# A change to a kernel

A Trainium2 kernel in raw Bass. Each change is traced through the code before it is run; then its result is given, and at the end why.

## The inputs

From the reference program:

~~~python
kernel_name = 'mk_decoder_postln_d1_seqx_r8_706f54'
~~~

The reference program's inputs, by name, type and shape:

~~~text
x: float32 [4, 512, 128]
ctx_1024: float32 [4, 77, 128]
L0_attn_W_in: float32 [642, 128]
L0_attn_conv_w: float32 [384, 1, 4]
L0_attn_conv_b: float32 [384]
L0_attn_A_log: float32 [2]
L0_attn_dt_bias: float32 [2]
L0_attn_D_skip: float32 [2]
L0_attn_W_out: float32 [128, 256]
L0_xattn_Wq: float32 [128, 128]
L0_xattn_bq: float32 [128]
L0_xattn_Wk: float32 [128, 128]
L0_xattn_bk: float32 [128]
L0_xattn_Wv: float32 [128, 128]
L0_xattn_bv: float32 [128]
L0_xattn_Wo: float32 [128, 128]
L0_xattn_bo: float32 [128]
L0_ffn_router_w: float32 [8, 128]
L0_ffn_w1: float32 [8, 256, 128]
L0_ffn_v1: float32 [8, 256, 128]
L0_ffn_w2: float32 [8, 256, 128]
~~~

## The kernel

This version passes the check below. Parts that the changes do not touch are left out, as marked.

~~~python
from contextlib import ExitStack
import numpy as np
import concourse.bass as bass
from concourse import mybir
F32 = mybir.dt.float32
F32R = mybir.dt.float32r
U32 = mybir.dt.uint32
ALU = mybir.AluOpType
ACT = mybir.ActivationFunctionType
AX = mybir.AxisListType
P = 128
NB, L, D = 4, 512, 128
NT = L // P
NS = 64
NC = 3
TAPS = 4
NH = 2
HA, DH, G, J = 16, 8, 4, 4
S = 77
E, FC = 8, 2
U = E * FC
EPS = 1e-5
UNDERFLOW = -110.0
LOG_TERMS = 8
SCALE = float(DH) ** -0.5
CW, CB, ALOG, DTB, DSK, BQ, BK, BV = 0, 12, 15, 17, 19, 21, 25, 29
NSMALL = 30
IDENT, TRI, LAST, ONES, MQ, MK, KEEP, IND, SELC, IOTA = 0, 128, 256, 384, 512, 513, 514, 515, 531, 539
NCST = 547
WZ, WX, WDT = 0, 256, 640
# ... lines 31 to 48 left out
def decoder_kernel(nc, x_feat, x_tok, ctx_feat, small, cst, bo_row, w_in, w_out, wq, wk, wv, wo,
                   router, w1, v1, w2, out):
    with ExitStack() as ctx:
        def sb(name, shape, dt=F32):
            return ctx.enter_context(nc.sbuf_tensor(name, shape, dt))
        def sem(name):
            return ctx.enter_context(nc.semaphore(name))
# ... lines 56 to 75 left out
        ones = con[:, ONES:ONES + P]
        cwh = sb("cwh", [P, NC * TAPS + NC])
        sel = sb("sel", [P, HA + E], F32R)
        aexp = sb("aexp", [P, NH])
        dtx = sb("dtx", [P, 5, NB * NT * NH])
        dta = sb("dta", [P, NB * NT * NH])
        sc = sb("sc", [P, NB, 4, NT * NH])
        kc = sb("kc", [P, NB, G, S], F32R)
        vc = sb("vc", [S, NB, D])
        half = sb("half", [P, NT])
        kst = sb("kst", [P, HA, S], F32R)
        vst = sb("vst", [P, HA, 32])
        scb = sb("scb", [P, 4, NT * NH])
        xt = sb("xt", [P, NT, D])
        raw = sb("raw", [P, NC, TAPS - 1 + L])
        acc = sb("acc", [P, NC, L])
        xs = sb("xs", [P, NC, L])
        gz = sb("gz", [P, NH, L])
        dd = sb("dd", [P, NH, L])
        bw = sb("bw", [P, NH, NT - 1, NS])
        st = sb("st", [NS, NH, NT - 1, D])
# ... lines 97 to 131 left out
        gm = x2c = rsum
        q32 = dd
        x1bo = res[0]
        def xtok(h, c):
            return raw[:, h, TAPS - 1 + c * P:TAPS - 1 + (c + 1) * P]
        F = [ctx.enter_context(nc.psum_tensor(f"front{i}", [P, 512], F32)) for i in range(4)]
        M = [ctx.enter_context(nc.psum_tensor(f"moe{i}", [P, 512], F32)) for i in range(3)]
        Y = ctx.enter_context(nc.psum_tensor("moe_y", [P, 512], F32))
        ld_x, ld_tok, ld_late, ld_ctx, ld_w, ld_c, ld_moe = (sem(n) for n in (
            "ld_x", "ld_tok", "ld_late", "ld_ctx", "ld_w", "ld_c", "ld_moe"))
        c_low, stored = sem("c_low"), sem("stored")
        su = {n: sem(f"su_{n}") for n in (
            "high", "low", "taps", "dt_p", "dt_x", "dt_neg", "dt_exp", "log1p", "dt", "dta", "aexp",
            "cs_p", "cs", "end_p", "end_d", "end_exp", "end_w", "total", "key_p", "key32", "keyH",
            "keyS", "key_in", "val_p", "val_in", "zero", "sel", "moeH", "moeL", "half")}
        counts = dict(
            proj=5, csb=2, xtT=2, btT=1, gdot=1, upd=2, ydot=2, wout_d=1, x1T=1, qdot=4, tsc=16,
            mT=1, ksc=HA, pv=4, wo_d=1, x2T=1, logit=1, ab=2 * U, w2d=U,
            raw_c=3, tap0=3, tanh_c=3, tanh_z=2, ecs_r=2, dec=2, xtok_r=2, x1h=1, q32_r=4, mt_r=1,
            prob=HA, attb_r=1, x2h=1, x2c_r=1, lexp=1, tanh_m=U, ye_r=E,
            conv=9, xs_r=3, gz_r=2, dd_r=8, bw_r=6, gm_r=1, m_r=8, s_r=6, y1_r=2,
            res0=1, res1=1, stat0=4, stat1=4, stat2=4, mv0=4, mv1=4, mv2=4,
            norm0=4, norm1=4, norm2=4, x1l=1, qh_r=4, qst_r=4, tmax=16, msplit=3,
            att_r=1, rs_r=1, x2l=1, lgv=10, topv=16, moe_u=U, moe_h=U,
            scb_r=1, copies=8, csd_r=2, yg_r=2, bo_r=1, eps0=1, eps1=1, eps2=1, rstd0=1, rstd1=1, rstd2=1,
            yadd=E,
        )
        done = {n: sem(n) for n in counts}
        def reach(eng, name, b, k, alone=False):
            if k <= 0:
                return
            v = counts[name] * b + k
            if not isinstance(v, int):
                if alone:
                    v = eng.to_reg(v)
                    eng.wait_ge(ld_c, 32)
                eng.wait_ge(done[name], v)
            elif v > 0:
                eng.wait_ge(done[name], v)
        def row(b):
            return bass.ds(b * L, L)
        block = ctx.enter_context(nc.Block())
        LAST_TAP = (2, 0, 1)
        AT_CONV, AT_SCAN, AT_GATE, AT_NORM1, AT_QUERY, AT_MAX, AT_SCORE, AT_SUM = (
            range(0, 2), range(2, 4), range(4, 5), range(5, 7), range(7, 8), range(8, 10), range(10, 14),
            range(14, 16))
        @block.sync
        def _(sp):
            sp.dma_start(win, w_in).then_inc(ld_w, 16)
            sp.dma_start(con[:, :], cst).then_inc(ld_c, 16)
            sp.dma_start(sm[:, :], small).then_inc(ld_c, 16)
            sp.dma_start(xf[:, :], x_feat).then_inc(ld_x, 16)
            sp.dma_start(cx, ctx_feat).then_inc(ld_ctx, 16)
            sp.dma_start(wqk[:, 1, :], wk).then_inc(ld_ctx, 16)
            sp.dma_start(wqk[:, 0, :], wq).then_inc(ld_ctx, 16)
            sp.dma_start(wvs[:, :], wv).then_inc(ld_ctx, 16)
            sp.dma_start(wout[:, :, :], w_out).then_inc(ld_late, 16)
            sp.dma_start(bo[:, :], bo_row).then_inc(ld_late, 16)
            sp.dma_start(wos[:, :], wo).then_inc(ld_late, 16)
            sp.dma_start(wr[:, :], router).then_inc(ld_late, 16)
            sp.dma_start(w1s[:, 0, :], w1).then_inc(ld_moe, 16)
            sp.dma_start(w1s[:, 1, :], v1).then_inc(ld_moe, 16)
            sp.dma_start(w2s[:, :, :], w2).then_inc(ld_moe, 16)
            def load_tokens(b):
                reach(sp, "res0", b - 1, 1)
                sp.dma_start(xt[:, :, :], x_tok[:, b, :, :]).then_inc(ld_tok, 16)
            def lower_c(b):
                reach(sp, "csd_r", b - 1, 2)
                reach(sp, "gdot", b - 1, 1)
                reach(sp, "xs_r", b, 1)
                sp.dma_start(clow[:, :], xs[NS:P, 2, :]).then_inc(c_low, 16)
            def store(b):
                reach(sp, "norm2", b, 4)
                sp.dma_start(out[:, b, :, :], res[2][:, :, :]).then_inc(stored, 16)
            load_tokens(0)
            lower_c(0)
            with sp.Fori(1, NB) as b:
                load_tokens(b)
                lower_c(b)
                store(b - 1)
                total = sp.to_reg(16 * b)
                sp.wait_ge(ld_c, 32)
                sp.wait_ge(stored, total)
            store(NB - 1)
            sp.wait_ge(stored, 16 * NB)
        @block.tensor
        def _(pe):
            def split3(o, wH, wL, xH, xL, signal):
                pe.matmul(o, wH, xH, start=True, stop=False)
                pe.matmul(o, wH, xL, start=False, stop=False)
                pe.matmul(o, wL, xH, start=False, stop=True).then_inc(signal, 1)
            def setup():
                pe.wait_ge(ld_x, 16)
                pe.wait_ge(ld_w, 16)
                for t in range(NB * NT):
                    mm = pe.matmul(F[0][:, NH * t:NH * t + NH], xf[:, t * P:(t + 1) * P],
                                   win[:, WDT:WDT + NH], start=True, stop=True)
                mm.then_inc(su["dt_p"], 1)
                pe.wait_ge(ld_c, 32)
                pe.wait_ge(su["dta"], 2)
                pe.matmul(F[1][:, 0:NB * NT * NH], tri, dta[:, :], start=True, stop=True).then_inc(su["cs_p"], 1)
                pe.wait_ge(su["cs"], 1)
                pe.matmul(F[2][:, 0:NB * NT * NH].rearrange("p (b c) -> p b c", b=NB), last,
                          sc[:, :, 0, :], start=True, stop=True).then_inc(su["end_p"], 1)
                pe.wait_ge(su["high"], 6)
                pe.wait_ge(su["low"], 6)
                pe.wait_ge(su["end_d"], 1)
                pe.wait_ge(su["total"], 1)
                for g in range(G):
                    split3(F[g][:, 0:NB * S], wkH[:, g * P:(g + 1) * P], wkL[:, g * P:(g + 1) * P],
                           cxH, cxL, su["key_p"])
                for b in range(NB):
                    mm = pe.matmul(M[0][0:S, b * D:(b + 1) * D], cx[:, b * S:(b + 1) * S], wvs[:, :],
                                   start=True, stop=True)
                mm.then_inc(su["val_p"], 1)
# ... lines 247 to 274 left out
            def experts_end(m):
                down(m, U - 2)
                down(m, U - 1)
            def units(m, which):
                if m is not None:
                    for u in which:
                        unit(m, u)
# ... lines 282 to 286 left out
            def front(b, m):
                def project(bank, col):
                    split3(F[bank][:, :], winH[:, col:col + P], winL[:, col:col + P],
                           xfH[:, row(b)], xfL[:, row(b)], done["proj"])
# ... lines 291 to 293 left out
                for h in range(NH):
                    reach(pe, "tap0", b, 1 + h)
                    for c in range(NT):
                        col = scb[:, 0, NH * c + h:NH * c + h + 1]
                        mm = pe.matmul(F[1 + h][:, c * P:(c + 1) * P], col.to_broadcast([P, P]), ident,
                                       start=True, stop=True)
                    mm.then_inc(done["csb"], 1)
                if m is not None:
                    columns(m)
# ... lines 303 to 308 left out
                for h in range(NH):
                    reach(pe, "xs_r", b, h + 2)
                    reach(pe, "gz_r", b, h + 1)
                    for c in range(NT):
                        mm = pe.transpose(F[(3, 0)[h]][:, c * P:(c + 1) * P], xs[:, h, c * P:(c + 1) * P], ident)
                    mm.then_inc(done["xtT"], 1)
                reach(pe, "dd_r", b, 4, alone=True)
                reach(pe, "ecs_r", b, 1, alone=True)
                for c in range(NT - 1):
                    mm = pe.transpose(F[1][:, c * NS:(c + 1) * NS], xs[0:NS, 2, c * P:(c + 1) * P], ident[0:NS, 0:NS])
                mm.then_inc(done["btT"], 1)
                pe.wait_ge(c_low, 16 * (b + 1))
                reach(pe, "dd_r", b, 8)
                reach(pe, "ecs_r", b, 2)
                for c in range(NT):
                    mm = pe.matmul(F[2][:, c * P:(c + 1) * P], xs[0:NS, 2, c * P:(c + 1) * P],
                                   clow[:, c * P:(c + 1) * P], start=True, stop=True)
                mm.then_inc(done["gdot"], 1)
                units(m, AT_SCAN)
                reach(pe, "bw_r", b, 6)
                reach(pe, "xtok_r", b, 2)
                for h in range(NH):
                    for c in range(NT - 1):
                        mm = pe.matmul(F[(1, 3)[h]][0:NS, c * P:(c + 1) * P], bw[:, h, c, :],
                                       xtok(h, c), start=True, stop=True)
                    mm.then_inc(done["upd"], 1)
                for h in range(NH):
                    reach(pe, "m_r", b, 4 * h + 4)
                    reach(pe, "csd_r", b, h + 1)
                    for c in range(NT):
                        o = F[(0, 2)[h]][:, c * P:(c + 1) * P]
                        mm = pe.matmul(o, xtok(h, c), dd[:, h, c * P:(c + 1) * P],
                                       start=True, stop=(c == 0))
                        if c:
                            reach(pe, "s_r", b, NH * c if c < NT - 1 else 6)
# ... lines 344 to 347 left out
                reach(pe, "yg_r", b, 2)
                for t in range(NT):
                    for h in range(NH):
                        mm = pe.matmul(F[1][:, t * D:(t + 1) * D], y1[:, h, t * P:(t + 1) * P],
                                       wout[:, h, :], start=(h == 0), stop=(h == NH - 1))
                mm.then_inc(done["wout_d"], 1)
                units(m, AT_NORM1)
                reach(pe, "norm0", b, 4)
                for t in range(NT):
                    mm = pe.transpose(F[3][:, t * P:(t + 1) * P], x1[:, t, :], ident)
                mm.then_inc(done["x1T"], 1)
                reach(pe, "x1h", b, 1)
                reach(pe, "x1l", b, 1)
                for g in range(G):
# ... lines 362 to 365 left out
                for i in range(NT * G):
# ... lines 367 to 373 left out
                    pe.matmul(F[g][:, 0:J * S], qst[:, g, t * P:(t + 1) * P],
                              kst[:, J * g:J * g + J, :].rearrange("p j s -> p (j s)"),
                              start=True, stop=True).then_inc(done["tsc"], 1)
                reach(pe, "msplit", b, 3)
                for t in range(NT):
# ... lines 379 to 382 left out
                def scores(h):
                    i = h % 2
                    reach(pe, "prob", b, h - 1)
                    pe.matmul(F[i][0:S, :], kst[:, h, :], qst[:, h // J, :], start=True, stop=False)
                    pe.matmul(F[i][0:S, :], sel[:, h:h + 1].to_broadcast([P, S]), mt[:, :],
                              start=False, stop=True).then_inc(done["ksc"], 1)
                def values(g):
                    reach(pe, "prob", b, J * g + J)
                    if g == 0:
                        reach(pe, "copies", b, 8)
                    for o, w in ((F[2], lambda h: vst[:, h, :]), (F[3], lambda h: ones[:, 32 * g:32 * g + 32])):
                        for j in range(J):
                            mm = pe.matmul(o[32 * j:32 * j + 32, :], w(J * g + j), pr[:, g % 2, j, :],
                                           start=(g == 0), stop=(g == G - 1))
                    mm.then_inc(done["pv"], 1)
                for h in range(HA):
                    scores(h)
                    g, j = divmod(h, J)
                    if j == 1:
                        units(m, AT_SCORE[g:g + 1])
                        if g:
                            values(g - 1)
                values(G - 1)
                units(m, AT_SUM)
                if m is not None:
                    experts_end(m)
                reach(pe, "attb_r", b, 1)
                for t in range(NT):
                    mm = pe.matmul(F[0][:, t * D:(t + 1) * D], att[:, t * P:(t + 1) * P], wos[:, :],
                                   start=True, stop=True)
                mm.then_inc(done["wo_d"], 1)
            setup()
            pe.wait_ge(su["key32"], G)
            pe.wait_ge(ld_late, 64)
            pe.wait_ge(su["zero"], 5)
# ... lines 418 to 431 left out
        def _(act):
            def setup():
                act.wait_ge(ld_w, 16)
                act.activation(winH[:, WZ:WX], win[:, WZ:WX], ACT.Copy, scale=0.5).then_inc(su["high"], 1)
                act.activation(winH[:, WX:WDT], win[:, WX:WDT], ACT.Copy).then_inc(su["high"], 1)
                act.wait_ge(ld_x, 16)
                act.activation(xfH[:, :], xf[:, :], ACT.Copy).then_inc(su["high"], 1)
                act.wait_ge(ld_c, 32)
                act.activation(aexp[:, :], sm[:, ALOG:ALOG + NH], ACT.Exp).then_inc(su["aexp"], 1)
                act.wait_ge(su["dt_neg"], 1)
                act.activation(dtx[:, 1, :], dtx[:, 1, :], ACT.Exp).then_inc(su["dt_exp"], 1)
                act.wait_ge(su["end_d"], 1)
                act.activation(sc[:, :, 2, :], sc[:, :, 2, :], ACT.Exp).then_inc(su["end_exp"], 1)
                act.wait_ge(su["end_p"], 1)
                act.activation(sc[:, :, 3, :], F[2][:, 0:NB * NT * NH].rearrange("p (b c) -> p b c", b=NB),
                               ACT.Exp).then_inc(su["total"], 1)
                act.wait_ge(ld_ctx, 64)
                act.activation(cxH, cx, ACT.Copy).then_inc(su["high"], 1)
                act.activation(wkH, wqk[:, 1, :], ACT.Copy).then_inc(su["high"], 1)
                act.activation(wqH[:, :], wqk[:, 0, :], ACT.Copy).then_inc(su["high"], 1)
                for g in range(G):
                    act.wait_ge(su["key_p"], g + 1)
                    if g:
                        act.wait_ge(su["keyS"], g)
                    act.activation(k32, F[g][:, 0:NB * S], ACT.Identity,
                                   bias=sm[:, BK + g:BK + g + 1]).then_inc(su["key32"], 1)
                act.wait_ge(su["taps"], 1)
            def setup_experts():
                act.wait_ge(ld_moe, 48)
                act.activation(w1H[:, 0, :], w1s[:, 0, :], ACT.Copy, scale=0.5).then_inc(su["moeH"], 1)
                act.activation(w1H[:, 1, :], w1s[:, 1, :], ACT.Copy).then_inc(su["moeH"], 1)
            def expert_out(m, e):
# ... lines 464 to 476 left out
            def units(m, which):
                if m is not None:
                    for u in which:
                        unit(m, u)
            def experts_end(m):
                expert_out(m, E - 2)
                expert_out(m, E - 1)
            def columns(m):
                reach(act, "x2T", m, 1)
                act.activation(x2H[:, :], F[0][:, :], ACT.Copy).then_inc(done["x2h"], 1)
                act.copy(x2c[:, :], F[0][:, :]).then_inc(done["x2c_r"], 1)
            def router(m):
                reach(act, "lgv", m, 2)
                act.activation(lg[:, 1, :, :], lg[:, 0, :, :], ACT.Exp).then_inc(done["lexp"], 1)
            def front(b, m):
                for i in range(NC):
                    reach(act, "proj", b, i + 1)
                    reach(act, "conv", b - 1, 9)
                    act.activation(raw[:, i, TAPS - 1:], F[1 + i][:, :], ACT.Copy).then_inc(done["raw_c"], 1)
                    reach(act, "xs_r", b - 1, 3)
                    act.activation(acc[:, i, :], F[1 + i][:, :], ACT.Identity,
                                   bias=cwh[:, NC * TAPS + i:NC * TAPS + i + 1],
                                   scale=cwh[:, TAPS * i + 3:TAPS * i + 4]).then_inc(done["tap0"], 1)
                for h in range(NH):
                    reach(act, "csb", b, h + 1)
                    reach(act, "csd_r", b - 1, 2)
                    act.activation(ecs[:, h, :], F[1 + h][0:NS, :], ACT.Exp).then_inc(done["ecs_r"], 1)
                if m is not None:
                    columns(m)
                for h in range(NH):
                    reach(act, "proj", b, 4 + h)
                    reach(act, "gz_r", b - 1, 2)
                    act.activation(gz[:, h, :], F[(3, 0)[h]][:, :], ACT.Tanh).then_inc(done["tanh_z"], 1)
                units(m, AT_CONV[0:1])
                if m is not None:
                    router(m)
                for k, i in enumerate(LAST_TAP):
                    reach(act, "conv", b, 7 + k)
                    act.activation(xs[:, i, :], acc[:, i, :], ACT.Tanh).then_inc(done["tanh_c"], 1)
                units(m, AT_CONV[1:])
                for h in range(NH):
                    reach(act, "dd_r", b, 4 * h + 4)
                    act.activation(dd[:, h, :], dd[:, h, :], ACT.Exp).then_inc(done["dec"], 1)
                for h in range(NH):
                    reach(act, "xtT", b, h + 1)
                    act.copy(raw[:, h, TAPS - 1:], F[(3, 0)[h]][:, :]).then_inc(done["xtok_r"], 1)
                units(m, AT_SCAN)
                units(m, AT_GATE)
                units(m, AT_NORM1)
                reach(act, "x1T", b, 1)
                act.activation(x1H[:, :], F[3][:, :], ACT.Copy).then_inc(done["x1h"], 1)
                for g in range(G):
                    reach(act, "qdot", b, g + 1)
                    reach(act, "qst_r", b, g - 1)
                    act.activation(q32[:, g % 2, :], F[g][:, :], ACT.Identity,
                                   bias=sm[:, BQ + g:BQ + g + 1]).then_inc(done["q32_r"], 1)
                units(m, AT_QUERY)
                units(m, AT_MAX)
                reach(act, "mT", b, 1)
                act.activation(mt[0:2 * HA, :], F[0][0:2 * HA, :], ACT.Copy).then_inc(done["mt_r"], 1)
                for h in range(HA):
                    g, j = divmod(h, J)
                    reach(act, "ksc", b, h + 1)
                    if g >= 2 and j == 0:
                        reach(act, "pv", b, g - 1)
                    act.activation(pr[0:S, g % 2, j, :], F[h % 2][0:S, :], ACT.Exp, scale=SCALE).then_inc(done["prob"], 1)
                    if j == 1:
                        units(m, AT_SCORE[g:g + 1])
                units(m, AT_SUM)
                if m is not None:
                    experts_end(m)
                reach(act, "att_r", b, 1)
                act.activation(att[:, :], att[:, :], ACT.Identity, bias=sm[:, BV:BV + 1]).then_inc(done["attb_r"], 1)
            setup()
            setup_experts()
# ... lines 552 to 560 left out
        def _(dve):
            def f32(ap):
                return ap.bitcast(F32)
            def over(ap, n):
                return ap.unsqueeze(1).broadcast_to([ap.shape[0], n, ap.shape[1]])
# ... lines 566 to 582 left out
            def setup():
                dve.wait_ge(ld_c, 32)
                dve.tensor_scalar(cwh[:, :], sm[:, CW:CW + NC * TAPS + NC], 0.5, None, ALU.mult).then_inc(su["taps"], 1)
                dve.wait_ge(su["high"], 2)
                dve.scalar_tensor_tensor(winL[:, WZ:WX], win[:, WZ:WX], 0.5, f32(winH[:, WZ:WX]),
                                         ALU.mult, ALU.subtract).then_inc(su["low"], 1)
                dve.tensor_tensor(winL[:, WX:WDT], win[:, WX:WDT], f32(winH[:, WX:WDT]), ALU.subtract).then_inc(su["low"], 1)
                dve.wait_ge(su["dt_p"], 1)
                dve.tensor_tensor(dtx[:, 0, :].rearrange("p (t h) -> p t h", h=NH),
                                  F[0][:, 0:NB * NT * NH].rearrange("p (t h) -> p t h", h=NH),
                                  over(sm[:, DTB:DTB + NH], NB * NT), ALU.add).then_inc(su["dt_x"], 1)
                dve.wait_ge(su["dt_x"], 1)
                dve.scalar_tensor_tensor(dtx[:, 1, :], dtx[:, 0, :], -1.0, dtx[:, 0, :], ALU.mult, ALU.min).then_inc(su["dt_neg"], 1)
                dve.wait_ge(su["high"], 3)
                dve.tensor_tensor(xfL[:, :], xf[:, :], f32(xfH[:, :]), ALU.subtract).then_inc(su["low"], 1)
                log1p()
                dve.scalar_tensor_tensor(sc[:, :, 1, :], dtx[:, 0, :].rearrange("p (b c) -> p b c", b=NB), 0.0,
                                         dtx[:, 1, :].rearrange("p (b c) -> p b c", b=NB),
                                         ALU.max, ALU.add).then_inc(su["dt"], 1)
                dve.wait_ge(su["dt"], 1)
                dve.wait_ge(su["aexp"], 1)
                for b in range(NB):
                    i = dve.scalar_tensor_tensor(
                        dta[:, b * NT * NH:(b + 1) * NT * NH].rearrange("p (t h) -> p t h", h=NH),
                        sc[:, b, 1, :].rearrange("p (t h) -> p t h", h=NH), -1.0, over(aexp[:, :], NT),
                        ALU.mult, ALU.mult)
                i.then_inc(su["dta"], 1)
                dve.wait_ge(su["dta"], 1)
                dve.tensor_scalar(dta[:, :], dta[:, :], UNDERFLOW, None, ALU.max).then_inc(su["dta"], 1)
                dve.wait_ge(su["cs_p"], 1)
                dve.tensor_copy(sc[:, :, 0, :], F[1][:, 0:NB * NT * NH].rearrange("p (b c) -> p b c", b=NB)).then_inc(su["cs"], 1)
                dve.wait_ge(su["cs"], 1)
                dve.wait_ge(su["end_p"], 1)
                dve.tensor_tensor(sc[:, :, 2, :], F[2][:, 0:NB * NT * NH].rearrange("p (b c) -> p b c", b=NB),
                                  sc[:, :, 0, :], ALU.subtract).then_inc(su["end_d"], 1)
                dve.wait_ge(su["end_exp"], 1)
                dve.tensor_tensor(sc[:, :, 2, :], sc[:, :, 2, :], sc[:, :, 1, :], ALU.mult).then_inc(su["end_w"], 1)
                dve.wait_ge(su["high"], 6)
                dve.tensor_tensor(cxL, cx, f32(cxH), ALU.subtract).then_inc(su["low"], 1)
                dve.tensor_tensor(wkL, wqk[:, 1, :], f32(wkH), ALU.subtract).then_inc(su["low"], 1)
                dve.tensor_tensor(wqL[:, :], wqk[:, 0, :], f32(wqH[:, :]), ALU.subtract).then_inc(su["low"], 1)
                for g in range(G):
                    dve.wait_ge(su["key32"], g + 1)
                    if g:
                        dve.wait_ge(su["key_in"], g)
                    dve.tensor_copy(kH, k32).then_inc(su["keyH"], 1)
                    dve.wait_ge(su["keyH"], g + 1)
                    dve.scalar_tensor_tensor(kst0, f32(kH), con[:, MK:MK + 1], k32,
                                             ALU.mult, ALU.add).then_inc(su["keyS"], 1)
                    dve.wait_ge(su["keyS"], g + 1)
                    dve.tensor_scalar(kc[:, :, g, :], kst0.rearrange("p (b s) -> p b s", b=NB),
                                      con[:, KEEP:KEEP + 1], None, ALU.mult).then_inc(su["key_in"], 1)
                dve.wait_ge(su["val_p"], 1)
                dve.tensor_copy(vc[:, :, :], M[0][0:S, :].rearrange("p (b d) -> p b d", b=NB)).then_inc(su["val_in"], 1)
# ... lines 637 to 645 left out
            def units(m, which):
                if m is not None:
                    for u in which:
                        unit(m, u)
            def statistics(k, b):
                if k == 2:
                    reach(dve, "yadd", b, E)
                else:
                    reach(dve, f"res{k}", b, 1)
                for t in range(NT):
                    dve.bn_stats(bst[:, k, t, :], res[k][:, t, :]).then_inc(done[f"stat{k}"], 1)
                for t in range(NT):
                    reach(dve, f"stat{k}", b, t + 1, alone=True)
                    dve.bn_aggr(mv[:, k, t, :], bst[:, k, t, :]).then_inc(done[f"mv{k}"], 1)
            def normalise(k, b, out):
                reach(dve, f"mv{k}", b, NT)
                reach(dve, f"rstd{k}", b, 1)
                for t in range(NT):
                    dve.tensor_scalar(out[:, t, :], res[k][:, t, :], mv[:, k, t, 0:1], rstd[:, k, 1, t:t + 1],
                                      ALU.subtract, ALU.mult).then_inc(done[f"norm{k}"], 1)
            def front(b, m):
                if m is not None:
                    add_attention(m)
                for s, k in enumerate((2, 1, 0)):
# ... lines 670 to 674 left out
                    for i in range(NC) if s < 2 else LAST_TAP:
# ... lines 676 to 679 left out
                        dve.scalar_tensor_tensor(acc[:, i, :], raw[:, i, k:k + L], cwh[:, TAPS * i + k:TAPS * i + k + 1],
                                                 acc[:, i, :], ALU.mult, ALU.add).then_inc(done["conv"], 1)
                for h in range(NH):
                    reach(dve, "tanh_z", b, h + 1)
                    dve.scalar_tensor_tensor(gz[:, h, :], gz[:, h, :], 1.0, F[(3, 0)[h]][:, :],
                                             ALU.add, ALU.mult).then_inc(done["gz_r"], 1)
                units(m, AT_CONV[0:1])
                reach(dve, "scb_r", b, 1)
                for h in range(NH):
                    reach(dve, "csb", b, h + 1)
                    reach(dve, "ecs_r", b, h + 1)
                    for c in range(NT):
                        dve.tensor_scalar(dd[:, h, c * P:(c + 1) * P], F[1 + h][:, c * P:(c + 1) * P],
                                          scb[:, 0, NH * c + h:NH * c + h + 1], 0.0,
                                          ALU.subtract, ALU.min).then_inc(done["dd_r"], 1)
                if not isinstance(b, int):
                    dve.wait_ge(c_low, 16 * b)
                units(m, AT_CONV[1:2])
                for k, i in enumerate(LAST_TAP):
                    reach(dve, "tanh_c", b, k + 1)
                    dve.scalar_tensor_tensor(xs[:, i, :], xs[:, i, :], 1.0, acc[:, i, :],
                                             ALU.add, ALU.mult).then_inc(done["xs_r"], 1)
                if m is not None:
                    router(m)
                reach(dve, "btT", b, 1)
                for h in range(NH):
                    for c in range(NT - 1):
                        dve.tensor_scalar(bw[:, h, c, :], F[1][:, c * NS:(c + 1) * NS],
                                          scb[:, 2, NH * c + h:NH * c + h + 1], None, ALU.mult).then_inc(done["bw_r"], 1)
                reach(dve, "gdot", b, 1)
                dve.tensor_tensor(gm[:, :].rearrange("p (c q) -> p c q", c=NT),
                                  F[2][:, :].rearrange("p (c q) -> p c q", c=NT), over(tri, NT),
                                  ALU.mult).then_inc(done["gm_r"], 1)
                units(m, AT_SCAN)
                reach(dve, "gm_r", b, 1)
                for h in range(NH):
                    reach(dve, "dec", b, h + 1)
                    for c in range(NT):
                        q = slice(c * P, (c + 1) * P)
                        dve.scalar_tensor_tensor(dd[:, h, q], dd[:, h, q], scb[:, 1, NH * c + h:NH * c + h + 1],
                                                 gm[:, q], ALU.mult, ALU.mult).then_inc(done["m_r"], 1)
                for c in range(NT - 1):
                    for h in range(NH):
                        new = F[(1, 3)[h]][0:NS, c * P:(c + 1) * P]
                        if c == 0:
                            reach(dve, "upd", b, h + 1)
                            i = dve.tensor_copy(st[:, h, 0, :], new)
                        else:
                            reach(dve, "s_r", b, NH * (c - 1) + h + 1)
                            i = dve.scalar_tensor_tensor(st[:, h, c, :], st[:, h, c - 1, :],
                                                         scb[0:NS, 3, NH * c + h:NH * c + h + 1], new,
                                                         ALU.mult, ALU.add)
                        i.then_inc(done["s_r"], 1)
                for h in range(NH):
                    reach(dve, "ydot", b, h + 1)
                    dve.scalar_tensor_tensor(y1[:, h, :], xs[:, h, :], sm[:, DSK + h:DSK + h + 1],
                                             F[(0, 2)[h]][:, :], ALU.mult, ALU.add).then_inc(done["y1_r"], 1)
                units(m, AT_GATE)
                reach(dve, "wout_d", b, 1)
                dve.wait_ge(ld_tok, 16 * (b + 1))
                dve.tensor_tensor(res[0][:, :, :], F[1][:, :].rearrange("p (t d) -> p t d", t=NT),
                                  xt[:, :, :], ALU.add).then_inc(done["res0"], 1)
                statistics(0, b)
                units(m, AT_NORM1)
                normalise(0, b, x1)
                reach(dve, "x1h", b, 1)
                dve.tensor_tensor(x1L[:, :], F[3][:, :], f32(x1H[:, :]), ALU.subtract).then_inc(done["x1l"], 1)
                for g in range(G):
                    reach(dve, "q32_r", b, g + 1)
                    dve.tensor_copy(qst[:, g, :], q32[:, g % 2, :]).then_inc(done["qh_r"], 1)
                    reach(dve, "qh_r", b, g + 1)
                    dve.scalar_tensor_tensor(qst[:, g, :], f32(qst[:, g, :]), con[:, MQ:MQ + 1], q32[:, g % 2, :],
# ... lines 752 to 763 left out
                dve.tensor_copy(smHL[:, :, 0, :], f32(smH[:, :, :])).then_inc(done["msplit"], 1)
                dve.tensor_tensor(smHL[:, :, 1, :], smax[:, :, :], f32(smH[:, :, :]), ALU.subtract).then_inc(done["msplit"], 1)
                units(m, AT_MAX[1:])
                units(m, AT_SCORE)
                reach(dve, "pv", b, G)
                dve.reciprocal(rsum[:, :], F[3][:, :]).then_inc(done["rs_r"], 1)
                units(m, AT_SUM)
                reach(dve, "rs_r", b, 1)
                dve.tensor_tensor(att[:, :], F[2][:, :], rsum[:, :], ALU.mult).then_inc(done["att_r"], 1)
                if m is not None:
                    statistics(2, m)
            def add_attention(b):
                reach(dve, "wo_d", b, 1)
# ... lines 777 to 780 left out
            def low_columns(b):
                reach(dve, "x2h", b, 1)
                reach(dve, "x2c_r", b, 1)
                dve.tensor_tensor(x2L[:, :], F[0][:, :], f32(x2H[:, :]), ALU.subtract).then_inc(done["x2l"], 1)
            def per_expert(ap):
                return ap.unsqueeze(2).broadcast_to([P, NT, E])
            def router_logits(b):
# ... lines 788 to 790 left out
                reach(dve, "lgv", b, 1)
                dve.tensor_tensor(lg[:, 0, :, :], logits, per_expert(lmx[:, 0, :]), ALU.subtract).then_inc(done["lgv"], 1)
            def router(b):
                step = [2]
                def then(i, alone=False):
                    i.then_inc(done["lgv"], 1)
                    step[0] += 1
                    reach(dve, "lgv", b, step[0], alone)
                reach(dve, "lexp", b, 1)
                then(dve.tensor_reduce(lmx[:, 1, :], lg[:, 1, :, :], AX.X, ALU.add))
                then(dve.reciprocal(lmx[:, 2, :], lmx[:, 1, :]))
                then(dve.tensor_tensor(lg[:, 2, :, :], lg[:, 1, :, :], per_expert(lmx[:, 2, :]), ALU.mult), alone=True)
                for t in range(NT):
                    dve.max(top[:, t, :], lg[:, 2, t, :]).then_inc(done["topv"], 1)
                for t in range(NT):
                    reach(dve, "topv", b, t + 1, alone=True)
                    dve.max_index(topi[:, t, :], top[:, t, :], lg[:, 2, t, :]).then_inc(done["topv"], 1)
                reach(dve, "topv", b, 2 * NT)
                then(dve.tensor_copy(topf[:, :, :], topi[:, :, :]))
                then(dve.tensor_tensor(lmx[:, 1, :], top[:, :, 0], top[:, :, 1], ALU.add))
                then(dve.reciprocal(lmx[:, 3, :], lmx[:, 1, :]))
                iota = con[:, IOTA:IOTA + E]
                for t in range(NT):
                    dve.tensor_scalar(lg[:, 3, t, :], iota, topf[:, t, 0:1], None, ALU.is_equal).then_inc(done["topv"], 1)
                for t in range(NT):
                    reach(dve, "topv", b, 2 * NT + t + 1)
                    dve.scalar_tensor_tensor(lg[:, 3, t, :], iota, topf[:, t, 1:2], lg[:, 3, t, :],
                                             ALU.is_equal, ALU.add).then_inc(done["topv"], 1)
                reach(dve, "topv", b, 4 * NT)
                then(dve.tensor_tensor(lg[:, 4, :, :], lg[:, 2, :, :], lg[:, 3, :, :], ALU.mult))
                then(dve.tensor_tensor(lg[:, 5, :, :], lg[:, 4, :, :], per_expert(lmx[:, 3, :]), ALU.mult))
# ... lines 822 to 834 left out
        def _(pool):
            def setup():
                pool.memset(half[:, :], -0.5).then_inc(su["half"], 1)
                pool.memset(raw[:, :, 0:TAPS - 1], 0.0).then_inc(su["zero"], 1)
                pool.memset(kst[:, :, :].bitcast(F32), 0.0).then_inc(su["zero"], 1)
                pool.memset(vst[:, :, :], 0.0).then_inc(su["zero"], 1)
                pool.memset(mt[:, :].bitcast(F32), 0.0).then_inc(su["zero"], 1)
                pool.wait_ge(su["zero"], 4)
                pool.memset(pr[64:P, :, :, :], 0.0).then_inc(su["zero"], 1)
                pool.wait_ge(su["zero"], 5)
                pool.wait_ge(ld_c, 32)
                pool.tensor_copy(sel[:, :], con[:, IND:IND + HA + E]).then_inc(su["sel"], 1)
            def setup_experts():
                pool.wait_ge(su["moeH"], 1)
                pool.tensor_scalar(w1s[:, 0, :], w1s[:, 0, :], 0.5, None, ALU.mult).then_inc(su["half"], 1)
                pool.wait_ge(su["half"], 2)
                pool.tensor_tensor(w1L[:, 0, :], w1s[:, 0, :], w1H[:, 0, :].bitcast(F32), ALU.subtract).then_inc(su["moeL"], 1)
                pool.wait_ge(su["moeH"], 2)
                pool.tensor_tensor(w1L[:, 1, :], w1s[:, 1, :], w1H[:, 1, :].bitcast(F32), ALU.subtract).then_inc(su["moeL"], 1)
            def expert_add(m, e):
                reach(pool, "yadd", m, e)
# ... lines 856 to 860 left out
                pool.tensor_tensor(res[2][:, :, :], ye[:, e % 2, :].rearrange("p (t d) -> p t d", t=NT),
                                   res[1 if e == 0 else 2][:, :, :], ALU.add).then_inc(done["yadd"], 1)
            def unit(m, u):
                if u >= 4 and u % 2 == 0:
                    expert_add(m, u // 2 - 2)
            def experts_end(m):
                expert_add(m, E - 2)
                expert_add(m, E - 1)
                deviation(2, m)
                reach(pool, "rstd2", m, 1, alone=True)
                for t in range(NT):
                    pool.tensor_scalar(res[2][:, t, :], res[2][:, t, :], mv[:, 2, t, 0:1], rstd[:, 2, 1, t:t + 1],
                                       ALU.subtract, ALU.mult).then_inc(done["norm2"], 1)
            def units(m, which):
                if m is not None:
                    for u in which:
                        unit(m, u)
            def deviation(k, b):
                reach(pool, f"mv{k}", b, NT, alone=True)
                pool.tensor_scalar(rstd[:, k, 0, :], mv[:, k, :, 1], EPS, None, ALU.add).then_inc(done[f"eps{k}"], 1)
                reach(pool, f"eps{k}", b, 1)
                pool.tensor_tensor(rstd[:, k, 1, :], rstd[:, k, 0, :], half[:, :], ALU.pow).then_inc(done[f"rstd{k}"], 1)
            def front(b, m):
                if m is not None:
                    deviation(1, m)
                reach(pool, "wo_d", b - 1, 1)
                pool.tensor_copy(scb[:, :, :], sc[:, b, :, :]).then_inc(done["scb_r"], 1)
                if isinstance(b, int):
                    pool.wait_ge(su["key_in"], G)
                    pool.wait_ge(su["val_in"], 1)
                    pool.wait_ge(su["zero"], 3)
                reach(pool, "scb_r", b, 1)
                for j in range(J):
                    reach(pool, "copies", b, j)
                    rows = slice(32 * j, 32 * j + 32)
                    pool.tensor_copy(kst[rows, j:HA:J, :], kc[rows, b, :, :]).then_inc(done["copies"], 1)
                reach(pool, "copies", b, J)
                for g in range(G):
                    pool.tensor_copy(vst[0:S, J * g:J * g + J, DH * g:DH * g + DH],
                                     vc[:, b, 32 * g:32 * g + 32].rearrange("p (j d) -> p j d", j=J)).then_inc(done["copies"], 1)
                units(m, AT_CONV)
                pool.wait_ge(c_low, 16 * (b + 1))
                for h in range(NH):
                    reach(pool, "ecs_r", b, h + 1)
                    pool.tensor_tensor(ecs[:, h, :], clow[:, :], ecs[:, h, :], ALU.mult).then_inc(done["csd_r"], 1)
                units(m, AT_SCAN)
                for h in range(NH):
                    reach(pool, "y1_r", b, h + 1)
                    pool.tensor_tensor(y1[:, h, :], y1[:, h, :], gz[:, h, :], ALU.mult).then_inc(done["yg_r"], 1)
                units(m, AT_GATE)
                deviation(0, b)
                units(m, AT_NORM1)
                reach(pool, "norm0", b, NT)
                pool.tensor_tensor(x1bo[:, :, :], x1[:, :, :], bo[:, :].unsqueeze(1).broadcast_to([P, NT, D]),
                                   ALU.add).then_inc(done["bo_r"], 1)
                units(m, AT_QUERY)
                units(m, AT_MAX)
                units(m, AT_SCORE)
                units(m, AT_SUM)
                if m is not None:
                    experts_end(m)
            setup()
            pool.wait_ge(su["end_w"], 1)
            pool.wait_ge(su["total"], 1)
            pool.wait_ge(ld_late, 64)
            setup_experts()
            front(0, None)
            with pool.Fori(1, NB) as b:
                front(b, b - 1)
# ... lines 930 to 933 left out
def kernel(**inputs):
# ... lines 935 to 971 left out
    args = {k: nc.dram_tensor(k, v.shape, mybir.dt.from_np(v.dtype), kind="ExternalInput").ap()
            for k, v in arrays.items()}
    out = nc.dram_tensor("out", (P, NB, NT, D), F32, kind="ExternalOutput").ap()
# ... lines 975 to 978 left out
~~~

## The check

Each version is built for the chip and then run in the instruction-level simulator with its race detector on. The run must end, and the outputs must be finite and agree with the reference within bounds. A version can fail by a data race, a semaphore race, a deadlock, NaN or inf, wrong values, a read of memory that it has not written, or a refusal by the build. The simulator fills memory that was never written with NaN and refuses most reads of bytes that still belong to an earlier tile. The race detector takes semaphore waits and drains, with what follows from them, as order. Queue order serves between TensorE's matmuls and transposes, except in the row-tile case below; on another engine it does not order a compute instruction's write after an earlier compute instruction's read, whatever the distance. It also counts as data races, when nothing orders them, two engines on one PSUM bank and 32-partition quadrant, reads included; two matmuls from different row tiles of one tiling mode into one bank and quadrant; and two Pool instructions in which different Q7 cores both read or both write the same 16 partitions, the cores being counted from each operand's start partition. A wait on an engine's compute instruction covers its earlier compute instructions. Most reads of SBUF or PSUM bytes last written under another tensor's name are refused, padding included.

## Change 1, to the kernel above

~~~diff
--- before.py
+++ after.py
@@ -142,14 +142,14 @@
         c_low, stored = sem("c_low"), sem("stored")
         su = {n: sem(f"su_{n}") for n in (
             "high", "low", "taps", "dt_p", "dt_x", "dt_neg", "dt_exp", "log1p", "dt", "dta", "aexp",
-            "cs_p", "cs", "end_p", "end_d", "end_exp", "end_w", "total", "key_p", "key32", "keyH",
+            "cs_p", "cs", "end_p", "end_d", "end_exp", "total", "key_p", "key32", "keyH",
             "keyS", "key_in", "val_p", "val_in", "zero", "sel", "moeH", "moeL", "half")}
         counts = dict(
             proj=5, csb=2, xtT=2, btT=1, gdot=1, upd=2, ydot=2, wout_d=1, x1T=1, qdot=4, tsc=16,
             mT=1, ksc=HA, pv=4, wo_d=1, x2T=1, logit=1, ab=2 * U, w2d=U,
-            raw_c=3, tap0=3, tanh_c=3, tanh_z=2, ecs_r=2, dec=2, xtok_r=2, x1h=1, q32_r=4, mt_r=1,
+            raw_c=3, tap0=3, tanh_c=3, tanh_z=2, ecs_r=2, dd_r=8, dec=2, xtok_r=2, x1h=1, q32_r=4, mt_r=1,
             prob=HA, attb_r=1, x2h=1, x2c_r=1, lexp=1, tanh_m=U, ye_r=E,
-            conv=9, xs_r=3, gz_r=2, dd_r=8, bw_r=6, gm_r=1, m_r=8, s_r=6, y1_r=2,
+            conv=9, xs_r=3, gz_r=2, bw_r=6, gm_r=1, m_r=2, s_r=6, y1_r=2,
             res0=1, res1=1, stat0=4, stat1=4, stat2=4, mv0=4, mv1=4, mv2=4,
             norm0=4, norm1=4, norm2=4, x1l=1, qh_r=4, qst_r=4, tmax=16, msplit=3,
             att_r=1, rs_r=1, x2l=1, lgv=10, topv=16, moe_u=U, moe_h=U,
@@ -172,9 +172,10 @@
             return bass.ds(b * L, L)
         block = ctx.enter_context(nc.Block())
         LAST_TAP = (2, 0, 1)
-        AT_CONV, AT_SCAN, AT_GATE, AT_NORM1, AT_QUERY, AT_MAX, AT_SCORE, AT_SUM = (
-            range(0, 2), range(2, 4), range(4, 5), range(5, 7), range(7, 8), range(8, 10), range(10, 14),
-            range(14, 16))
+        AT_CONV, AT_SCAN, AT_GATE, AT_NORM, AT_QUERY, AT_MAX, AT_SCORE = (
+            range(0, 3), range(3, 5), range(5, 6), range(6, 8), range(8, 9), range(9, 11), range(11, 16))
+        def at_score(g):
+            return AT_SCORE[2 * g:2 * g + 2] if g < 2 else AT_SCORE[g + 2:g + 3]
         @block.sync
         def _(sp):
             sp.dma_start(win, w_in).then_inc(ld_w, 16)
@@ -313,13 +314,11 @@
                         mm = pe.transpose(F[(3, 0)[h]][:, c * P:(c + 1) * P], xs[:, h, c * P:(c + 1) * P], ident)
                     mm.then_inc(done["xtT"], 1)
                 reach(pe, "dd_r", b, 4, alone=True)
-                reach(pe, "ecs_r", b, 1, alone=True)
                 for c in range(NT - 1):
                     mm = pe.transpose(F[1][:, c * NS:(c + 1) * NS], xs[0:NS, 2, c * P:(c + 1) * P], ident[0:NS, 0:NS])
                 mm.then_inc(done["btT"], 1)
                 pe.wait_ge(c_low, 16 * (b + 1))
                 reach(pe, "dd_r", b, 8)
-                reach(pe, "ecs_r", b, 2)
                 for c in range(NT):
                     mm = pe.matmul(F[2][:, c * P:(c + 1) * P], xs[0:NS, 2, c * P:(c + 1) * P],
                                    clow[:, c * P:(c + 1) * P], start=True, stop=True)
@@ -333,7 +332,7 @@
                                        xtok(h, c), start=True, stop=True)
                     mm.then_inc(done["upd"], 1)
                 for h in range(NH):
-                    reach(pe, "m_r", b, 4 * h + 4)
+                    reach(pe, "m_r", b, h + 1)
                     reach(pe, "csd_r", b, h + 1)
                     for c in range(NT):
                         o = F[(0, 2)[h]][:, c * P:(c + 1) * P]
@@ -351,7 +350,7 @@
                         mm = pe.matmul(F[1][:, t * D:(t + 1) * D], y1[:, h, t * P:(t + 1) * P],
                                        wout[:, h, :], start=(h == 0), stop=(h == NH - 1))
                 mm.then_inc(done["wout_d"], 1)
-                units(m, AT_NORM1)
+                units(m, AT_NORM)
                 reach(pe, "norm0", b, 4)
                 for t in range(NT):
                     mm = pe.transpose(F[3][:, t * P:(t + 1) * P], x1[:, t, :], ident)
@@ -399,11 +398,10 @@
                     scores(h)
                     g, j = divmod(h, J)
                     if j == 1:
-                        units(m, AT_SCORE[g:g + 1])
+                        units(m, at_score(g))
                         if g:
                             values(g - 1)
                 values(G - 1)
-                units(m, AT_SUM)
                 if m is not None:
                     experts_end(m)
                 reach(pe, "attb_r", b, 1)
@@ -507,22 +505,31 @@
                     reach(act, "proj", b, 4 + h)
                     reach(act, "gz_r", b - 1, 2)
                     act.activation(gz[:, h, :], F[(3, 0)[h]][:, :], ACT.Tanh).then_inc(done["tanh_z"], 1)
+                reach(act, "scb_r", b, 1)
+                for h in range(NH):
+                    for c in range(NT):
+                        act.activation(dd[:, h, c * P:(c + 1) * P], F[1 + h][:, c * P:(c + 1) * P], ACT.Relu,
+                                       bias=scb[:, 0, NH * c + h:NH * c + h + 1], scale=-1.0).then_inc(done["dd_r"], 1)
+                for h in range(NH):
+                    reach(act, "dd_r", b, NT * (h + 1))
+                    act.activation(dd[:, h, :], dd[:, h, :], ACT.Exp, scale=-1.0).then_inc(done["dec"], 1)
                 units(m, AT_CONV[0:1])
                 if m is not None:
                     router(m)
                 for k, i in enumerate(LAST_TAP):
                     reach(act, "conv", b, 7 + k)
                     act.activation(xs[:, i, :], acc[:, i, :], ACT.Tanh).then_inc(done["tanh_c"], 1)
-                units(m, AT_CONV[1:])
-                for h in range(NH):
-                    reach(act, "dd_r", b, 4 * h + 4)
-                    act.activation(dd[:, h, :], dd[:, h, :], ACT.Exp).then_inc(done["dec"], 1)
+                units(m, AT_CONV[1:2])
+                units(m, AT_CONV[2:])
                 for h in range(NH):
                     reach(act, "xtT", b, h + 1)
-                    act.copy(raw[:, h, TAPS - 1:], F[(3, 0)[h]][:, :]).then_inc(done["xtok_r"], 1)
+                    for c in range(NT):
+                        i = act.mul(xtok(h, c), F[(3, 0)[h]][:, c * P:(c + 1) * P],
+                                    scb[:, 1, NH * c + h:NH * c + h + 1])
+                    i.then_inc(done["xtok_r"], 1)
                 units(m, AT_SCAN)
                 units(m, AT_GATE)
-                units(m, AT_NORM1)
+                units(m, AT_NORM)
                 reach(act, "x1T", b, 1)
                 act.activation(x1H[:, :], F[3][:, :], ACT.Copy).then_inc(done["x1h"], 1)
                 for g in range(G):
@@ -541,8 +548,7 @@
                         reach(act, "pv", b, g - 1)
                     act.activation(pr[0:S, g % 2, j, :], F[h % 2][0:S, :], ACT.Exp, scale=SCALE).then_inc(done["prob"], 1)
                     if j == 1:
-                        units(m, AT_SCORE[g:g + 1])
-                units(m, AT_SUM)
+                        units(m, at_score(g))
                 if m is not None:
                     experts_end(m)
                 reach(act, "att_r", b, 1)
@@ -615,8 +621,6 @@
                 dve.wait_ge(su["end_p"], 1)
                 dve.tensor_tensor(sc[:, :, 2, :], F[2][:, 0:NB * NT * NH].rearrange("p (b c) -> p b c", b=NB),
                                   sc[:, :, 0, :], ALU.subtract).then_inc(su["end_d"], 1)
-                dve.wait_ge(su["end_exp"], 1)
-                dve.tensor_tensor(sc[:, :, 2, :], sc[:, :, 2, :], sc[:, :, 1, :], ALU.mult).then_inc(su["end_w"], 1)
                 dve.wait_ge(su["high"], 6)
                 dve.tensor_tensor(cxL, cx, f32(cxH), ALU.subtract).then_inc(su["low"], 1)
                 dve.tensor_tensor(wkL, wqk[:, 1, :], f32(wkH), ALU.subtract).then_inc(su["low"], 1)
@@ -684,23 +688,16 @@
                     dve.scalar_tensor_tensor(gz[:, h, :], gz[:, h, :], 1.0, F[(3, 0)[h]][:, :],
                                              ALU.add, ALU.mult).then_inc(done["gz_r"], 1)
                 units(m, AT_CONV[0:1])
-                reach(dve, "scb_r", b, 1)
-                for h in range(NH):
-                    reach(dve, "csb", b, h + 1)
-                    reach(dve, "ecs_r", b, h + 1)
-                    for c in range(NT):
-                        dve.tensor_scalar(dd[:, h, c * P:(c + 1) * P], F[1 + h][:, c * P:(c + 1) * P],
-                                          scb[:, 0, NH * c + h:NH * c + h + 1], 0.0,
-                                          ALU.subtract, ALU.min).then_inc(done["dd_r"], 1)
                 if not isinstance(b, int):
                     dve.wait_ge(c_low, 16 * b)
-                units(m, AT_CONV[1:2])
                 for k, i in enumerate(LAST_TAP):
                     reach(dve, "tanh_c", b, k + 1)
                     dve.scalar_tensor_tensor(xs[:, i, :], xs[:, i, :], 1.0, acc[:, i, :],
                                              ALU.add, ALU.mult).then_inc(done["xs_r"], 1)
+                units(m, AT_CONV[1:2])
                 if m is not None:
                     router(m)
+                units(m, AT_CONV[2:])
                 reach(dve, "btT", b, 1)
                 for h in range(NH):
                     for c in range(NT - 1):
@@ -714,10 +711,7 @@
                 reach(dve, "gm_r", b, 1)
                 for h in range(NH):
                     reach(dve, "dec", b, h + 1)
-                    for c in range(NT):
-                        q = slice(c * P, (c + 1) * P)
-                        dve.scalar_tensor_tensor(dd[:, h, q], dd[:, h, q], scb[:, 1, NH * c + h:NH * c + h + 1],
-                                                 gm[:, q], ALU.mult, ALU.mult).then_inc(done["m_r"], 1)
+                    dve.tensor_tensor(dd[:, h, :], dd[:, h, :], gm[:, :], ALU.mult).then_inc(done["m_r"], 1)
                 for c in range(NT - 1):
                     for h in range(NH):
                         new = F[(1, 3)[h]][0:NS, c * P:(c + 1) * P]
@@ -740,8 +734,9 @@
                 dve.tensor_tensor(res[0][:, :, :], F[1][:, :].rearrange("p (t d) -> p t d", t=NT),
                                   xt[:, :, :], ALU.add).then_inc(done["res0"], 1)
                 statistics(0, b)
-                units(m, AT_NORM1)
+                units(m, AT_NORM[0:1])
                 normalise(0, b, x1)
+                units(m, AT_NORM[1:])
                 reach(dve, "x1h", b, 1)
                 dve.tensor_tensor(x1L[:, :], F[3][:, :], f32(x1H[:, :]), ALU.subtract).then_inc(done["x1l"], 1)
                 for g in range(G):
@@ -767,7 +762,6 @@
                 units(m, AT_SCORE)
                 reach(dve, "pv", b, G)
                 dve.reciprocal(rsum[:, :], F[3][:, :]).then_inc(done["rs_r"], 1)
-                units(m, AT_SUM)
                 reach(dve, "rs_r", b, 1)
                 dve.tensor_tensor(att[:, :], F[2][:, :], rsum[:, :], ALU.mult).then_inc(done["att_r"], 1)
                 if m is not None:
@@ -881,10 +875,10 @@
                 reach(pool, f"eps{k}", b, 1)
                 pool.tensor_tensor(rstd[:, k, 1, :], rstd[:, k, 0, :], half[:, :], ALU.pow).then_inc(done[f"rstd{k}"], 1)
             def front(b, m):
-                if m is not None:
-                    deviation(1, m)
                 reach(pool, "wo_d", b - 1, 1)
                 pool.tensor_copy(scb[:, :, :], sc[:, b, :, :]).then_inc(done["scb_r"], 1)
+                if m is not None:
+                    deviation(1, m)
                 if isinstance(b, int):
                     pool.wait_ge(su["key_in"], G)
                     pool.wait_ge(su["val_in"], 1)
@@ -909,18 +903,17 @@
                     pool.tensor_tensor(y1[:, h, :], y1[:, h, :], gz[:, h, :], ALU.mult).then_inc(done["yg_r"], 1)
                 units(m, AT_GATE)
                 deviation(0, b)
-                units(m, AT_NORM1)
+                units(m, AT_NORM)
                 reach(pool, "norm0", b, NT)
                 pool.tensor_tensor(x1bo[:, :, :], x1[:, :, :], bo[:, :].unsqueeze(1).broadcast_to([P, NT, D]),
                                    ALU.add).then_inc(done["bo_r"], 1)
                 units(m, AT_QUERY)
                 units(m, AT_MAX)
                 units(m, AT_SCORE)
-                units(m, AT_SUM)
                 if m is not None:
                     experts_end(m)
             setup()
-            pool.wait_ge(su["end_w"], 1)
+            pool.wait_ge(su["end_exp"], 1)
             pool.wait_ge(su["total"], 1)
             pool.wait_ge(ld_late, 64)
             setup_experts()
~~~

### Trace

1. Diff in order.
- `su`: `end_w` removed. `counts`: `dd_r=8` listed with the ACT names, `m_r` 8 to 2.
- Unit ranges: CONV 0-2, SCAN 3-4, GATE 5, NORM 6-7, QUERY 8, MAX 9-10, SCORE 11-15, with `at_score(g)`.
- PE: two `ecs_r` waits dropped, `m_r` wait becomes `h + 1`, range names changed.
- ACT: `Relu` from F[1], F[2] into `dd`, Exp with scale -1, and `act.mul` into `xtok`.
- DVE: `end_w` product gone, `dd` block gone with its `scb_r`, `csb` and `ecs_r` waits, `m` is one `tensor_tensor` per head, units moved.
- Pool: `scb` copy ahead of `deviation(1, m)`; the start waits on `end_exp`.

2. Arithmetic of the decay. `csb` multiplies a broadcast column by `ident`, so F[1+h][p, q] = cs[q]. The old form was min(cs[q] - cs[p], 0), then Exp. Relu(-F + scb0) is max(cs[p] - cs[q], 0), its exact negative, and Exp with `scale=-1.0` gives the same factor, at most 1. No overflow arises.

3. Where did dt go? It was in `m` (`scb[:, 1]`) and in `sc[:, :, 2]` (the `end_w` product). Now `xtok` is x^T times `scb[:, 1, NH*c+h]`. After the transpose the partition is the token, so the per-partition scale is dt of that token. `xtok(h, c)` is the operand of both `upd` (with `bw`, now only exp(end-cs)) and `ydot` (with `dd`). Each product gets dt once. `y1` takes the skip from `xs`, which is unscaled. Values agree.

4. Setup. Does Pool copy `sc` slot 1 before it is written? Pool waits `end_exp`; ACT increments it after waiting `end_d`; DVE increments `end_d` after its own `wait_ge(su["dt"], 1)` and `wait_ge(su["cs"], 1)`. Slots 0, 1 and 2 are therefore ordered, and `total` orders slot 3. Bank F[2]: ACT reads it for `total` after `end_d`, so DVE and ACT do not overlap there; PE still waits on both before the key matmuls.

5. `dd` writes now come from ACT. Who used those bytes in b-1? `q32 = dd`: DVE reads end with the `qst` instructions, ahead of `att_r`, and ACT waits `att_r` at the end of b-1. PE `ydot` precedes `x1T`, which ACT also waited on. ACT's own q32 writes are reached through `q32_r`, DVE, `att_r`. Inside b, the in-place Exp waits `dd_r` 4 and 8, and DVE waits `dec` 1 and 2 before its multiply. Ordered.

6. PSUM F[1] and F[2]. The `ecs` loop waits `csb` 1 and 2 before the first Relu, so both banks are complete. PE rewrites F[1] (`btT`) after `dd_r` 4 and F[2] (`gdot`) after `dd_r` 8. Those are ACT increments that follow both `ecs` activations, so dropping the `ecs_r` waits loses nothing. DVE no longer reads these banks at that time.

7. `dd_r` was a DVE increment, and PE and ACT gained DVE history from it. What leaned on that? PE's transposes wait `gz_r` and `xs_r` (2, then 3) themselves, covering F[3], F[0] and xs. ACT's `xtok` writes over `raw` follow `conv` 9, so the taps have read `raw`. PE reads of `xtok` in b-1 end before `x1T`, and `raw_c` of b comes later on ACT.

8. `xtok_r` is put on the c=3 `mul` only. A wait on it covers c=0..2; PE waits `xtok_r` 2 before writing F[3] in `upd` and F[0] in `ydot`. A [P, 1] scale from SBUF is a legal ACT operand, as the Trainium skill's page "ScalarE: Activation LUTs" says for scale and bias.

9. DVE lost its `scb_r` wait, yet reads `scb[:, 2]` in `bw` and `scb[0:NS, 3]` in the state loop. It waits `btT`; PE issued `btT` after `dd_r` 4; ACT made that after `reach(act, "scb_r", b, 1)`. The chain holds. For the overwrite, Pool waits `wo_d` of b-1, behind `attb_r` (ACT's reads) and, through `att_r`, DVE's reads.

10. `m_r`: two increments per block, PE waits 2b+1 and 2b+2; the count is 2. `gm[:, :]` must be 512 wide: it aliases `x2c`, which takes `F[0][:, :]`, so shapes match `dd[:, h, :]`.

11. Pool order. With `deviation(1, m)` after the `scb` copy, `scb_r` no longer covers the pow into `rstd`. Copy j=1 starts at partition 32, so cores 0-1 serve partitions that cores 2-3 served in the pow; is that a Q7 conflict? Copy j=0 starts at 0 and keeps the same cores. Before j=1, `reach(pool, "copies", b, 1)` waits on copy 0, which covers the earlier pow. It closes there. The Trainium skill's "GPSIMD Engine Reference" page asks for such a completion wait where a Pool instruction reads partitions that a different core wrote in the preceding Pool instruction.

12. Coverage of units. `at_score`: g=0 gives 11, 12; g=1 gives 13, 14; g=2 gives 15; g=3 gives an empty slice. With 0-10 earlier, every unit runs once on PE and ACT; DVE and Pool use the ranges whole or in complementary slices. Left-out lines hold some QUERY, MAX and CONV calls; not guessed at.

13. Deadlock. In b=1 (m=0), PE unit 2 may need DVE unit 1, which stands after `xs_r`; that waits `tanh_c`, and ACT gets there after Relu, Exp, unit 0 and `router`, needing `csb`, `scb_r`, `conv` and `lgv`, among others. None needs PE past unit 1. DVE unit 2 follows `router`, which waits `lexp`, made on ACT before `tanh_c`.
SCAN 3-4: all engines place them before `upd`; ACT's `xtok` needs `xtT`, which PE has issued.
NORM: DVE runs 6, `normalise`, 7. PE runs 6, 7, then waits `norm0`. PE unit 7 can depend on DVE units up to 6, which precede `normalise`; `rstd0` comes from Pool's `deviation(0, b)`, ahead of Pool's NORM units. DVE unit 7 waits only on PE and ACT unit 7, both ahead of `x1T`. No loop.
SCORE: at h=1 PE does 11 and 12 before scores(2), ACT after `prob` 2; values(0) at h=5 precedes ACT's wait `pv` 1 at h=8. The last trip, m=2 at b=3, repeats the pattern.

14. Moved waits. Pool's `scb` copy still waits `wo_d` of b-1, so ACT's earlier `scb_r` wait in b cannot hang. Every printed use of `AT_NORM1`, `AT_SUM` and `end_w` is replaced. Pool's `expert_add(0)` moves from GATE to SCAN; its own waits lie partly in left-out lines.

15. Weighing. The riskiest new access is ACT's write of `dd`, shared with `q32`; `reach(act, "att_r", b, 1)` and the `x1T` wait order it. The Pool reordering is next, closed by the `copies` wait. What remains are unit internals in left-out lines. Forecast: the version should pass.

Verdict before the run: it passes the check (chance of passing: 86 in 100).

### Result

The version passed the check.

## Why change 1 passed

A near version produced NaN or inf:

~~~text
NonfiniteError: dt.float32@front2_set+128:[[512, 128], [1, 128]]_acted has 127 nonfinite elements, 0.775146484375%
~~~

From that version to this one (the hunks that bear on the fault; 7 others are left out):

~~~diff
--- before.py
+++ after.py
@@ -509,7 +509,9 @@
                 for h in range(NH):
                     for c in range(NT):
-                        i = act.activation(dd[:, h, c * P:(c + 1) * P], F[1 + h][:, c * P:(c + 1) * P], ACT.Exp,
-                                           bias=scb[:, 4, NH * c + h:NH * c + h + 1])
-                    i.then_inc(done["dec"], 1)
+                        act.activation(dd[:, h, c * P:(c + 1) * P], F[1 + h][:, c * P:(c + 1) * P], ACT.Relu,
+                                       bias=scb[:, 0, NH * c + h:NH * c + h + 1], scale=-1.0).then_inc(done["dd_r"], 1)
+                for h in range(NH):
+                    reach(act, "dd_r", b, NT * (h + 1))
+                    act.activation(dd[:, h, :], dd[:, h, :], ACT.Exp, scale=-1.0).then_inc(done["dec"], 1)
                 units(m, AT_CONV[0:1])
                 if m is not None:
@@ -711,8 +712,5 @@
                 for h in range(NH):
                     reach(dve, "dec", b, h + 1)
-                    for c in range(NT):
-                        q = slice(c * P, (c + 1) * P)
-                        dve.scalar_tensor_tensor(dd[:, h, q], dd[:, h, q], 1.0,
-                                                 gm[:, q], ALU.min, ALU.mult).then_inc(done["m_r"], 1)
+                    dve.tensor_tensor(dd[:, h, :], dd[:, h, :], gm[:, :], ALU.mult).then_inc(done["m_r"], 1)
                 for c in range(NT - 1):
                     for h in range(NH):
~~~

`F[1 + h]` holds cs[q] along the columns of each chunk. Each step of cs comes from `dta`, a product with -1.0 held at or above `UNDERFLOW`, so where q precedes p the difference cs[q] - cs[p] is zero or positive and can be large. That half is discarded only later, by `over(tri, NT)` inside `gm`. The exponent must therefore be bounded before Exp. `ACT.Relu` with `scale=-1.0` and bias `scb[:, 0, ...]` gives max(cs[p] - cs[q], 0), and Exp with `scale=-1.0` stays at or below 1.

The near version ran Exp straight from PSUM with `scb[:, 4, ...]` as bias (its filling is not printed; by its use the negated sum), and clamped on DVE afterwards with `ALU.min` against 1.0. The message names `front2_set+128`, a 128 by 128 block: head 1, chunk 1. There, 127 of 16384 activated elements (0.775%) were nonfinite. The deciding rule is the check's: inf on the way fails, even if a later instruction would remove it.

By the code, min(inf, 1.0) is 1 and the mask then removes it, so a chip would likely return the right numbers; not run.

The dt move balances too: `act.mul` puts `scb[:, 1, ...]` into `xtok`, the operand of both `upd` and `ydot`.

The trace in hindsight. The forecast was right. Step 2 decided it: it wrote the new form as max(cs[p] - cs[q], 0), bounded the factor by 1 and ruled out overflow, which is the failure the near run shows. Step 3's account of dt holds as well. Step 13 leaned on left-out lines for what each `unit` waits on, as in "PE unit 2 may need DVE unit 1" and "DVE unit 7 waits only on PE and ACT unit 7"; the pass settles in the simulator that no deadlock arises. It likewise settles the `dd`/`q32` sharing that step 15 called riskiest, and the Pool order of step 11, for the checker only.

To carry over. When a masked decay exp(cs[q] - cs[p]) is moved to another engine or fused, check that the exponent is clamped before Exp: a min or a mask afterwards comes too late for a check that rejects inf on the way.
